# A change to a kernel

A Trainium2 kernel in raw Bass. Each change is traced through the code before it is run; then its result is given, and at the end why.

## The inputs

From the reference program:

~~~python
kernel_name = 'mk_early_fusion_d2_tok_img256_r4_790c99'
~~~

The reference program's inputs, by name, type and shape:

~~~text
x: float32 [64, 64, 64, 4]
txt: float32 [64, 32, 64]
L0_tok_W: float32 [128, 4]
L0_tok_b: float32 [128]
L0_attn_Win: float32 [64, 64]
L0_attn_bin_: float32 [64]
L0_attn_Wout: float32 [64, 64]
L0_attn_bout: float32 [64]
L0_attn_A: float32 [4, 64, 64]
L0_attn_Bm: float32 [4, 64, 64]
L0_attn_Cm: float32 [4, 64, 64]
L0_attn_Dm: float32 [4, 64, 64]
L0_ffn_gate_w: float32 [64, 16]
L0_ffn_gate_b: float32 [16]
L0_ffn_w1: float32 [16, 64, 128]
L0_ffn_b1: float32 [16, 128]
L0_ffn_w2: float32 [16, 128, 64]
L0_ffn_b2: float32 [16, 64]
L0_ffn_gamma: float32 [64]
L0_ffn_beta: float32 [64]
L1_attn_Wq: float32 [64, 512]
L1_attn_bq: float32 [512]
L1_attn_Wk: float32 [64, 512]
L1_attn_bk: float32 [512]
L1_attn_Wv: float32 [64, 512]
L1_attn_bv: float32 [512]
L1_attn_Wu: float32 [512, 64]
L1_attn_bu: float32 [64]
L1_ffn_U_i: float32 [64, 64]
L1_ffn_V_i: float32 [64, 64]
L1_ffn_b_i: float32 [64]
L1_ffn_U_f: float32 [64, 64]
L1_ffn_V_f: float32 [64, 64]
L1_ffn_b_f: float32 [64]
L1_ffn_U_c: float32 [64, 64]
L1_ffn_V_c: float32 [64, 64]
L1_ffn_b_c: float32 [64]
L1_ffn_U_o: float32 [64, 64]
L1_ffn_V_o: float32 [64, 64]
L1_ffn_b_o: float32 [64]
~~~

## The kernel

This version passes the check below. Parts that the changes do not touch are left out, as marked.

~~~python
from contextlib import ExitStack
import concourse.bass as bass
from concourse import mybir
F32 = mybir.dt.float32
F32R = mybir.dt.float32r
BF16 = mybir.dt.bfloat16
ALU = mybir.AluOpType
ACT = mybir.ActivationFunctionType
AX_X = mybir.AxisListType.X
def early_fusion(nc, x, txt, tok_W, tok_b, Win, bin_, Wout, bout, A, Bm, Cm, Dm,
                 gate_w, gate_b, w1, b1, w2, b2, gamma, beta,
                 Wq, bq, Wk, bk, Wv, bv, Wu, bu,
                 U_i, V_i, b_i, U_c, V_c, b_c, U_o, V_o, b_o, out, UPTO=99):
    NB, TX, D, NF = x.shape
    TT = txt.shape[1]
    T = TX + TT
    NM = T // 2
    NK = NM // 2
    TOK = T * NB
    L = A.shape[0]
    HD = tok_W.shape[0]
    E, _, F = w1.shape
    NH = Wq.shape[1] // D
    NP = NH // 2
    EPS = 1e-5
    NEG = -1e30
    CH = 8
    NC = NM // CH
    KC = 4
    NJ = NK // KC
    QM = 4
    NQ = NM // QM
    GB = 4
    NG = NB // GB
    WBW = T // 2 + T - 1
    assert NB == 64 and D == 64 and F == 128 and T % 4 == 0 and NK % KC == 0
    with ExitStack() as ctx:
        def sb(name, shape, dt=F32):
            return ctx.enter_context(nc.sbuf_tensor(name, shape, dt))
        def sem(name):
            return ctx.enter_context(nc.semaphore(name))
        H = sb("H", [128, NM, D])
        X = sb("X", [128, NM, D])
        UT = sb("UT", [128, NK, 2, D])
        UF = sb("UF", [128, NK, 128])
        Y1 = sb("Y1", [128, NM * D])
        Y2 = sb("Y2", [128, NM * D])
        XC = sb("XC", [128, NM * D])
        BIG = sb("BIG", [128, 32 * D * NF])
        XS = sb("XS", [128, TOK], F32R)
# ... lines 51 to 66 left out
        BB = sb("BB", [D, L, 2, D])
        WQKh = sb("WQKh", [128, 2, NH * D], F32R)
        WQKl = sb("WQKl", [128, 2, NH * D], F32R)
        WB = sb("WB", [128, L, WBW + 1])
# ... lines 71 to 100 left out
        UIO = sb("UIO", [D + 1, 128])
        UG = sb("UG", [D + 1, 128])
        VIO = sb("VIO", [D, 128])
        VG = sb("VG", [D, 128])
        sems = {}
        def S(name):
            if name not in sems:
                sems[name] = sem(name)
            return sems[name]
        PS = ctx.enter_context(nc.psum_tensor("PS", [128, 8, 512], F32))
        W1s = Y1[:, 0:E * F].rearrange("p (e f) -> p e f", e=E)
        WQs = Y1[:, E * F:E * F + 2 * NH * D].rearrange("p (a c) -> p a c", a=2)
        GPT = UT[:, :, :, :].rearrange("p k h d -> p (k h d)").bitcast(BF16)[:, 0:NM * 3 * E]
        GP = UF[:, :, :].rearrange("p k c -> p (k c)").bitcast(BF16)
        PSb = PS[:, :, :].bitcast(BF16)
        MO = BIG[:, 0:TOK]
        Rb = Y2[:, 0:2048].rearrange("p (a c) -> p a c", a=4)
        Hb = XC[:, 0:2048].rearrange("p (a c) -> p a c", a=4)
        XF = BIG[0:D + 1, 0:TOK]
        AO = BIG[0:D, 0:TOK]
        QK = [t.rearrange("p (a c) -> p a c", a=2 * NP) for t in (UT[:, :, :, :].rearrange("p k h d -> p (k h d)"),
                                                                  UF[:, :, :].rearrange("p k c -> p (k c)"))]
        Pb = Y1[0:T, 0:4 * NH * T].rearrange("p (n a h j) -> p n a h j", n=4, a=2, h=NP)
        XT = XC[0:T, NP * GB * T:NP * GB * T + 2 * GB * D].rearrange("p (n b d) -> p n b d", n=2, b=GB)
        PT = Y2[0:T, 0:2 * NH * T].rearrange("p (n a c) -> p n a c", n=2, a=2)
# ... lines 126 to 129 left out
        TC = UTf[:, 256:320]
        Cb = UTf[0:D, 320:448].rearrange("p (a c) -> p a c", a=2)
        HC = UTf[0:D, 448:512]
        HB = UTf[0:D, 512:768].rearrange("p (a c) -> p a c", a=4)
        Yt = Y1[:, :].rearrange("p (m d) -> p m d", d=D)
        Xr = BIG[:, :].rearrange("p (m c) -> p m c", c=D * NF)
        def halves(t):
            return t[:, :, :].rearrange("p (k h) d -> p k h d", h=2)
        def view_km(t):
            return t[:, :, :].rearrange("p (h k) d -> p k h d", h=2)
        def ssm_scale(pool, l, j):
            n = l * NJ + j
            sj = slice(j * KC * 2, (j + 1) * KC * 2)
            pool.wait_ge(S("s_v"), n + 1)
            pool.tensor_tensor(st[:, 3, sj], st[:, 2, sj], mhalf[:, 0:KC * 2], ALU.pow).then_inc(S("s_r"), 1)
            pool.wait_ge(S("s_r"), n + 1)
            pool.tensor_tensor(ssm_cols(UT, j).rearrange("p (a d) -> p a d", d=D),
                               XC[:, j * 512:j * 512 + 512].rearrange("p (a d) -> p a d", d=D),
                               st[:, 3, sj].unsqueeze(2).to_broadcast([128, KC * 2, D]), ALU.mult).then_inc(S("s_un"), 1)
        def ssm_cols(t, j):
            return t[:, j * KC:(j + 1) * KC, :, :].rearrange("p k h d -> p (k h d)")
        def ln_dve(dve, p, src, ready):
            def front(c):
                n = p * NC + c + 1
                sc = slice(c * CH, (c + 1) * CH)
                ready(c)
                dve.tensor_reduce(st[:, 0, sc], src[:, sc, :], AX_X, ALU.add).then_inc(S("ln_s"), 1)
                dve.wait_ge(S("ln_s"), n)
                dve.tensor_scalar(st[:, 1, sc], st[:, 0, sc], -1.0 / D, None, ALU.mult).then_inc(S("ln_m"), 1)
                dve.wait_ge(S("ln_m"), n)
                dve.tensor_tensor(XC[:, c * 512:c * 512 + 512].rearrange("p (a d) -> p a d", d=D), src[:, sc, :],
                                  st[:, 1, sc].unsqueeze(2).to_broadcast([128, CH, D]), ALU.add).then_inc(S("ln_c"), 1)
            def back(c):
                n = p * NC + c + 1
                sc = slice(c * CH, (c + 1) * CH)
                dve.wait_ge(S("ln_q"), n)
                dve.tensor_reduce(st[:, 2, sc], Y2[:, c * 512:c * 512 + 512].rearrange("p (a d) -> p a d", d=D),
                                  AX_X, ALU.add).then_inc(S("ln_v0"), 1)
                dve.wait_ge(S("ln_v0"), n)
                dve.tensor_scalar(st[:, 2, sc], st[:, 2, sc], 1.0 / D, EPS, ALU.mult, ALU.add).then_inc(S("ln_v"), 1)
# ... lines 170 to 174 left out
        def ln_act(act, p):
            for c in range(NC):
                act.wait_ge(S("ln_c"), p * NC + c + 1)
                act.activation(Y2[:, c * 512:c * 512 + 512], XC[:, c * 512:c * 512 + 512], ACT.Square).then_inc(S("ln_q"), 1)
        def ln_pool(pool, p, dst, gamma_too=False):
            for c in range(NC):
                n = p * NC + c + 1
                sc = slice(c * CH, (c + 1) * CH)
                pool.wait_ge(S("ln_v"), n)
                pool.tensor_tensor(st[:, 3, sc], st[:, 2, sc], mhalf[:, 0:CH], ALU.pow).then_inc(S("ln_r"), 1)
                pool.wait_ge(S("ln_r"), n)
                pool.tensor_tensor(dst(c), XC[:, c * 512:c * 512 + 512].rearrange("p (a d) -> p a d", d=D),
                                   st[:, 3, sc].unsqueeze(2).to_broadcast([128, CH, D]), ALU.mult).then_inc(S("ln_o"), 1)
                if gamma_too:
                    pool.wait_ge(S("ln_o"), n)
                    pool.tensor_tensor(dst(c), dst(c), gam[:, :].unsqueeze(1).to_broadcast([128, CH, D]), ALU.mult).then_inc(S("f_g"), 1)
        def xcol(c, f):
            v = Xr[:, c * CH:(c + 1) * CH, :].rearrange("p m (i f) -> p (m i) f", f=NF)
            return v[:, :, f]
        def bank4(b):
            return PS[:, b, :].rearrange("p (k c) -> p k c", k=KC)
        def grant(eng, name, n):
            for _ in range(n):
                eng.nop().then_inc(S(name), 1)
        def XSp():
            return XS[:, :].rearrange("p (m a c) -> p m a c", a=2, c=128)
        def xs_pe(pe, r, lnp):
            for c in range(NC):
                pe.wait_ge(S("ln_o"), lnp * NC + c + 1)
                if c >= 2 or r:
                    pe.wait_ge(S("xs_l"), 2 * (r * NC + c - 1))
                for k in range(4):
                    last = pe.transpose(PS[:, 4 + c % 2, k * 128:k * 128 + 128],
                                        X[:, c * CH + 2 * k:c * CH + 2 * k + 2, :].rearrange("p m d -> p (m d)"), ident[:, :])
                last.then_inc(S("xs_tp"), 1)
        def xs_act(act, r):
            for c in range(NC):
                act.wait_ge(S("xs_tp"), r * NC + c + 1)
                for a in range(2):
                    act.activation(XSp()[0:64, 4 * c:4 * c + 4, a, :], bank4(4 + c % 2)[64 * a:64 * a + 64], ACT.Copy).then_inc(S("xs_h"), 1)
        def xs_dve(dve, r):
            for c in range(NC):
                for a in range(2):
                    dve.wait_ge(S("xs_h"), 2 * (r * NC + c) + a + 1)
                    dve.tensor_tensor(XSp()[64:128, 4 * c:4 * c + 4, a, :], bank4(4 + c % 2)[64 * a:64 * a + 64],
                                      XSp()[0:64, 4 * c:4 * c + 4, a, :].bitcast(F32), ALU.subtract).then_inc(S("xs_l"), 1)
        def has(d, k, first, drain):
            return not (first and k < d) and not (drain and k >= d)
        DRAIN = 4
        def att_loop(eng, step):
            for k in range(8):
                step(0, k, first=True)
            with eng.Fori(1, NB // 8 - 1) as i:
                for k in range(8):
                    step(i, k)
            for k in range(8):
                step(NB // 8 - 1, k, last=True)
            for k in range(DRAIN):
                step(NB // 8, k, drain=True)
        block = ctx.enter_context(nc.Block())
        @block.sync
        def _(sp):
# ... lines 237 to 263 left out
            sp.dma_start(Wus[:, :, :], Wu.rearrange("(c p) o -> p c o", p=128)).then_inc(S("ld_at"), 16)
            for dst, lo, hi in ((UIO, (U_i, b_i), (U_o, b_o)), (UG, (U_c, b_c), (U_c, b_c)), (VIO, (V_i, None), (V_o, None)),
                                (VG, (V_c, None), (V_c, None))):
                for h, (w, b) in enumerate((lo, hi)):
                    sp.dma_start(dst[0:D, 64 * h:64 * h + 64], w).then_inc(S("ld_ls"), 16)
                    if b is not None:
                        sp.dma_start(dst[D:D + 1, 64 * h:64 * h + 64], b.rearrange("(a n) -> a n", a=1)).then_inc(S("ld_ls"), 16)
            for t, v, n in ((gbr, gate_b, E), (gam, gamma, D), (bet, beta, D)):
# ... lines 272 to 275 left out
            with sp.Fori(0, T // 4) as i:
                sp.wait_ge(S("l_out"), 2 * i + 2)
                for h in range(2):
                    sp.dma_start(ov[h, :, bass.ds(2 * i, 2), :], X[64 * h:64 * h + 64, bass.ds(2 * i, 2), :]).then_inc(S("st"), 16)
            sp.wait_ge(S("st"), 16 * 2 * (T // 4))
        @block.gpsimd
        def _(pool):
            done = {}
            def seq(ins, name):
                done[name] = done.get(name, 0) + 1
                ins.then_inc(S(name), 1)
                pool.wait_ge(S(name), done[name])
# ... lines 288 to 315 left out
            if UPTO > 2:
                for i, (w, h, lo) in enumerate(((W1s, W1h, W1l), (WQs, WQKh, WQKl), (GWs, GWh, GWl))):
                    pool.wait_ge(S("whi"), i + 1)
                    seq(pool.tensor_tensor(lo[:, :, :] if i < 2 else lo[:, :], w[:, :, :] if i < 2 else w[:, :],
                                       (h[:, :, :] if i < 2 else h[:, :]).bitcast(F32), ALU.subtract), "wlo")
                pool.wait_ge(S("ld_at"), 16 * 6)
                pool.wait_ge(S("ld_ls"), 16 * 12)
                for t, f in ((bqk[:, 0, :], D ** -0.5), (UIO[:, :], 0.5), (VIO[:, :], 0.25), (VG[:, :], 0.5)):
                    seq(pool.tensor_scalar(t, t, f, None, ALU.mult), "wsc")
                pool.wait_ge(S("ld_moe"), 16 * 8)
# ... lines 326 to 333 left out
            with pool.Fori(0, L) as l:
                for j in range(NJ):
                    n = l * NJ + j
                    sl = slice(j * 512, j * 512 + 512)
                    pool.wait_ge(S("s_gelu"), n + 1)
                    pool.tensor_tensor(Y1[:, sl], Y2[:, sl], ssm_cols(UT, j), ALU.add).then_inc(S("s_y"), 1)
# ... lines 340 to 356 left out
            def step(i, k, first=False, last=False, drain=False):
                B = 8 * i + k
                if not has(1, k, first, drain):
                    return
                pool.wait_ge(S("a_rv"), B)
                Pn = Pb[:, (k - 1) % 4, :, :, :].rearrange("p a h j -> p (a h) j")
                pool.tensor_tensor(Pn, Pn, am[:, (k - 1) % 4, 3, :].unsqueeze(2).to_broadcast([T, NH, T]), ALU.mult).then_inc(S("a_pn"), 1)
# ... lines 364 to 369 left out
        def _(act):
# ... lines 371 to 375 left out
            for s in range(2):
                r = slice(64 * s, 64 * s + 64)
                act.dma_start(bds[r, 0, r], Win).then_inc(S("ld_bd"), 16)
                act.dma_start(bds[r, 1:L + 1, r], Dm.rearrange("l o i -> o l i")).then_inc(S("ld_bd"), 16)
# ... lines 380 to 383 left out
            for i in range(nsq + 1):
                act.wait_ge(S("p_kry"), i + 1)
                nxt = (Am if i == 0 else (Am2 if i % 2 else Am))
                act.activation(nxt[:, 1, :, :], PS[0:D, 1, 0:L * D].rearrange("p (l m) -> p l m", l=L), ACT.Copy).then_inc(S("p_at"), 1)
            act.wait_ge(S("p_wm"), 1)
# ... lines 389 to 401 left out
            with act.Fori(0, L) as l:
                for w in range(NJ + 3):
                    if w < NJ:
                        sl = slice(w * 512, w * 512 + 512)
                        act.wait_ge(S("s_y1"), l * NJ + w + 1)
                        act.activation(Y2[:, sl], Y1[:, sl], ACT.Gelu).then_inc(S("s_gelu"), 1)
                    if 0 <= w - 1 < NJ:
                        j = w - 1
                        sl = slice(j * 512, j * 512 + 512)
                        act.wait_ge(S("s_c"), l * NJ + j + 1)
                        act.activation(Y2[:, sl], XC[:, sl], ACT.Square).then_inc(S("s_q"), 1)
# ... lines 413 to 443 left out
            def q_evac(g, par, tile):
                sc, bi = (D ** -0.5, bqk[:, 0, tile:tile + 1]) if tile < NP else (1.0, bqk[:, 1, tile - NP:tile - NP + 1])
                act.wait_ge(S("a_q"), 2 * NP * g + tile + 1)
                act.activation(QK[par][:, tile, :], PS[:, tile % 2, 0:GB * T], ACT.Identity, bias=bi, scale=sc).then_inc(S("q_ev"), 1)
            def step(i, k, first=False, last=False, drain=False):
                B, g, bb = 8 * i + k, 2 * i + k // 4, k % 4
                if not drain and not (last and k >= 4):
                    if bb == 0 and not (first and k == 0):
                        act.wait_ge(S("a_s"), 4 * g)
                    q_evac(g + 1, (k // 4 + 1) % 2, 2 * bb)
                    q_evac(g + 1, (k // 4 + 1) % 2, 2 * bb + 1)
                if bb == 0 and not drain:
                    act.wait_ge(S("a_xt"), g + 1)
                    if not first:
                        act.wait_ge(S("a_z"), 4 * g - 4)
                    act.activation(XT[:, (k // 4) % 2, :, :], PS[0:T, 1, 0:GB * D].rearrange("p (b d) -> p b d", d=D), ACT.Copy).then_inc(S("xt_ev"), 1)
                if has(2, k, first, drain):
                    act.wait_ge(S("a_t"), B - 1)
                    if has(4, k, first, False):
                        act.wait_ge(S("a_z"), B - 3)
                    act.activation(PT[:, k % 2, :, :], PS[0:T, 6:8, 0:NP * T], ACT.Copy).then_inc(S("pt_ev"), 1)
                if has(3, k, first, drain):
                    zg, zb = (k - 3) // 4, (k - 3) % 4
                    act.wait_ge(S("a_z"), B - 2)
                    if zb == 0 and not first:
                        act.wait_ge(S("a_o"), 2 * i + zg - 1)
                    act.activation(Zg[zg % 2][:, :, zb, :], PS[:, 0, 0:NP * T].rearrange("p (h c) -> p h c", h=NP), ACT.Copy).then_inc(S("z_ev"), 1)
                if bb == 3 and not (first and k < 4):
                    act.wait_ge(S("a_o"), g)
                    o = AO.rearrange("p (t b) -> p b t", b=NB)[:, bass.ds(g * GB - GB, GB), :]
                    ps = PS[0:D, 1, 0:GB * T].rearrange("p (b t) -> p b t", b=GB)
                    act.activation(o[:, :, 1:T], ps[:, :, 1:T], ACT.Identity, bias=bus[:, 1:2]).then_inc(S("o_ev"), 1)
                    act.activation(o[:, :, 0:1], ps[:, :, 0:1], ACT.Identity, bias=bus[:, 0:1]).then_inc(S("o_ev"), 1)
                if not drain:
                    act.wait_ge(S("a_sub"), B + 1)
                    Pn = Pb[:, k % 4, :, :, :].rearrange("p a h j -> p (a h j)")
# ... lines 480 to 487 left out
            for q in range(NQ):
                act.wait_ge(S("x_tp"), q + 1)
                act.activation(XF[0:D, q * 512:(q + 1) * 512], PS[0:D, q % 2, :], ACT.Copy).then_inc(S("x_f"), 1)
            def gates(i, u, first=False):
                t = 4 * i + u
                act.wait_ge(S("l_v"), t + 1)
                act.activation(Tb[:, u % 2, :], PS[:, 2 + u % 2, 0:128], ACT.Tanh).then_inc(S("l_t"), 1)
                act.wait_ge(S("l_c"), t + 1)
                act.activation(TC[64:128, :], Cb[:, 1, :], ACT.Tanh).then_inc(S("l_tc"), 1)
# ... lines 497 to 502 left out
        def _(dve):
# ... lines 504 to 514 left out
            for i in range(nsq + 1):
# ... lines 516 to 519 left out
                if i < nsq:
                    nxt = Am2 if (i + 1) % 2 else Am
                    dve.tensor_copy(nxt[:, 0, :, :], PS[0:D, 2, 0:L * D].rearrange("p (l m) -> p l m", l=L)).then_inc(S("p_am"), 1)
            dve.wait_ge(S("p_w"), 1)
# ... lines 524 to 534 left out
            def ready(c):
                if c < TX // 2 // CH:
                    dve.wait_ge(S("tokf"), (NF - 1) * (c + 1))
                else:
                    dve.wait_ge(S("ld_txt"), 32)
            ln_dve(dve, 0, H, ready)
# ... lines 541 to 558 left out
            with dve.Fori(0, L) as l:
# ... lines 560 to 564 left out
                def back(j):
                    n = l * NJ + j + 1
                    sj = slice(j * KC * 2, (j + 1) * KC * 2)
                    dve.wait_ge(S("s_q"), n)
                    dve.tensor_reduce(st[:, 2, sj], Y2[:, j * 512:j * 512 + 512].rearrange("p (a d) -> p a d", d=D),
                                      AX_X, ALU.add).then_inc(S("s_v0"), 1)
                    dve.wait_ge(S("s_v0"), n)
                    dve.tensor_scalar(st[:, 2, sj], st[:, 2, sj], lnab[:, bass.ds(l, 1), 0], lnab[:, bass.ds(l, 1), 1],
                                      ALU.mult, ALU.add).then_inc(S("s_v"), 1)
                for w in range(NJ + 2):
# ... lines 575 to 580 left out
                    if 0 <= w - 1 < NJ:
                        j = w - 1
                        n = l * NJ + j + 1
                        sj = slice(j * KC * 2, (j + 1) * KC * 2)
                        y = Y1[:, j * 512:j * 512 + 512].rearrange("p (a d) -> p a d", d=D)
                        dve.wait_ge(S("s_y"), n)
# ... lines 587 to 608 left out
            def link(ins):
                nch[0] += 1
                ins.then_inc(S("gchain"), 1)
                dve.wait_ge(S("gchain"), nch[0])
            def g3(i):
                return Y1[:, NM * E * i:NM * E * (i + 1)].rearrange("p (m e) -> p m e", e=E)
            def bm(i):
                return gs[:, i, :].unsqueeze(2).to_broadcast([128, NM, E])
            revb = rev[:, :].unsqueeze(1).to_broadcast([128, NM, E])
            LG, SC, K1, K2 = g3(0), g3(1), g3(2), g3(3)
            dve.wait_ge(S("ld_moe"), 16 * 8)
            dve.wait_ge(S("rev"), E)
            for h, (a, b) in enumerate(((0, 32), (32, NM))):
                dve.wait_ge(S("gt_mm"), h + 1)
                link(dve.tensor_tensor(LG[:, a:b, :], PS[:, h, 0:(b - a) * E].rearrange("p (m e) -> p m e", e=E),
                                       gbr[:, :].unsqueeze(1).to_broadcast([128, b - a, E]), ALU.add))
            for r, K in ((0, K1), (1, K2)):
                link(dve.tensor_reduce(gs[:, r, :], LG, AX_X, ALU.max))
                link(dve.tensor_tensor(SC, LG, bm(r), ALU.is_equal))
                link(dve.tensor_tensor(SC, SC, revb, ALU.mult))
                link(dve.tensor_reduce(gs[:, 2, :], SC, AX_X, ALU.max))
                link(dve.tensor_tensor(K, revb, bm(2), ALU.is_equal))
                if r == 0:
                    link(dve.scalar_tensor_tensor(LG, K, -3e38, LG, ALU.mult, ALU.add))
            link(dve.tensor_tensor(gs[:, 3, :], gs[:, 1, :], gs[:, 0, :], ALU.subtract))
            dve.wait_ge(S("g_exp"), 1)
            link(dve.tensor_scalar(gs[:, 5, :], gs[:, 4, :], 1.0, None, ALU.add))
            link(dve.reciprocal(gs[:, 6, :], gs[:, 5, :]))
            link(dve.tensor_tensor(gs[:, 7, :], gs[:, 4, :], gs[:, 6, :], ALU.mult))
            link(dve.tensor_tensor(K1, K1, bm(6), ALU.mult))
            link(dve.tensor_tensor(K2, K2, bm(7), ALU.mult))
            link(dve.tensor_tensor(LG, K1, K2, ALU.add))
            gp = GPT.rearrange("p (m g e) -> p m g e", g=3, e=E)
            link(dve.tensor_copy(gp[:, :, 0, :], LG))
            link(dve.tensor_tensor(SC, LG, gp[:, :, 0, :], ALU.subtract))
            link(dve.tensor_copy(gp[:, :, 1, :], SC))
            link(dve.tensor_tensor(K1, SC, gp[:, :, 1, :], ALU.subtract))
            dve.tensor_copy(gp[:, :, 2, :], K1).then_inc(S("g_gp"), 1)
            with dve.Fori(0, NQ // 2) as i:
                for qq in range(2):
                    for e in range(E):
                        n = i * 2 * E + qq * E + e
                        dve.wait_ge(S("m_r"), n + 5)
                        dve.wait_ge(S("m_g"), n + 1)
                        dve.wait_ge(S("m_d"), n + 1)
                        dve.tensor_tensor(Hb[:, e % 4, :], PS[:, 4 + e % 2, :], Rb[:, e % 4, :], ALU.mult).then_inc(S("m_h"), 1)
            def moe_sum(c):
                for q in (2 * c, 2 * c + 1):
                    dve.wait_ge(S("mo_tp"), q + 1)
                    ps = PS[:, 4 + q % 2, :].rearrange("p (m a d) -> p m a d", a=2, d=D)
                    y = Yt[:, q * QM:(q + 1) * QM, :]
                    dve.tensor_tensor(y, ps[:, :, 0, :], X[:, q * QM:(q + 1) * QM, :], ALU.add).then_inc(S("mo_y"), 1)
                    dve.wait_ge(S("mo_y"), 2 * q + 1)
                    dve.tensor_tensor(y, ps[:, :, 1, :], y, ALU.add).then_inc(S("mo_y"), 1)
                dve.wait_ge(S("mo_y"), 4 * c + 4)
            if UPTO <= 3:
                dve.wait_ge(S("m_mo"), 2 + NQ)
                return
            dve.wait_ge(S("hb"), 2)
            ln_dve(dve, 2, Yt, moe_sum)
            def residual(c):
                sc = slice(c * CH, (c + 1) * CH)
                dve.wait_ge(S("f_g"), c + 1)
                dve.tensor_tensor(H[:, sc, :], H[:, sc, :], X[:, sc, :], ALU.add).then_inc(S("f_h"), 1)
                dve.wait_ge(S("f_h"), c + 1)
            ln_dve(dve, 3, H, residual)
            xs_dve(dve, 1)
            if UPTO <= 4:
                return
            xsb = XS[:, :].rearrange("p (t b) -> p b t", b=NB)
            def step(i, k, first=False, last=False, drain=False):
                B, g, bb = 8 * i + k, 2 * i + k // 4, k % 4
                stage = bb == 0 and not drain and not (last and k >= 4)
                if stage and not (first and k == 0):
                    dve.wait_ge(S("a_xt"), g)
                    dve.wait_ge(S("a_q"), 2 * NP * g)
                if has(1, k, first, drain):
                    s1 = am[:, (k - 1) % 4, :, :]
                    dve.wait_ge(S("a_e"), B)
                    dve.tensor_reduce(s1[:, 1, :], Pb[:, (k - 1) % 4, :, :, :].rearrange("p a h j -> p (a h) j"),
                                      AX_X, ALU.add).then_inc(S("a_sm"), 1)
                    dve.wait_ge(S("a_sm"), B)
                    dve.reciprocal(s1[:, 2, :], s1[:, 1, :]).then_inc(S("a_rc"), 1)
                    dve.wait_ge(S("a_rc"), B)
                    dve.tensor_scalar(s1[:, 3, :], s1[:, 2, :], valid[:, 0:1], None, ALU.mult).then_inc(S("a_rv"), 1)
                if drain:
                    return
                ps = PS[0:T, 2 + 2 * (k % 2):4 + 2 * (k % 2), 0:NP * T].rearrange("p a (h j) -> p a h j", h=NP)
                dve.wait_ge(S("a_s"), B + 1)
                dve.tensor_reduce(am[:, k % 4, 0, :], ps, AX_X, ALU.max).then_inc(S("a_mx"), 1)
                if stage:
                    dve.tensor_copy(XSg[:, (k // 4 + 1) % 2, :, :], xsb[:, bass.ds(GB * g + GB, GB), :]).then_inc(S("a_st"), 1)
                dve.wait_ge(S("a_mx"), B + 1)
                if not (first and k < 4):
                    dve.wait_ge(S("a_t"), B - 3)
                mx = am[:, k % 4, 0, :].rearrange("p (a h) -> p a h", a=2)
                for a in range(2):
                    dve.tensor_tensor(Pb[:, k % 4, a, :, :], ps[:, a, :, :], mx[:, a, :].unsqueeze(2).to_broadcast([T, NP, T]),
                                      ALU.subtract).then_inc(S("a_sub%d" % a if a == 0 else "a_sub"), 1)
            dve.wait_ge(S("mask"), 4)
            dve.wait_ge(S("xs_l"), 4 * NC)
            dve.tensor_copy(XSg[:, 0, :, :], xsb[:, 0:GB, :]).then_inc(S("a_st"), 1)
            att_loop(dve, step)
            if UPTO <= 5:
                dve.wait_ge(S("o_ev"), 2 * NG)
                return
            def att_residual(c):
                dve.wait_ge(S("ao_tp"), c + 1)
                hc = H[:, c * CH:(c + 1) * CH, :]
                dve.tensor_tensor(hc, hc, PS[:, 4 + c % 2, :].rearrange("p (m d) -> p m d", d=D), ALU.add).then_inc(S("a_h"), 1)
                dve.wait_ge(S("a_h"), c + 1)
            ln_dve(dve, 4, H, att_residual)
            def cell(i, u, first=False):
                t = 4 * i + u
                tb = Tb[:, u % 2, :]
                dve.wait_ge(S("l_t"), t + 1)
                dve.scalar_tensor_tensor(Cb[:, 0, :], tb[0:64, 0:64], 1.0, tb[0:64, 64:128], ALU.add, ALU.mult).then_inc(S("l_a"), 1)
                dve.wait_ge(S("l_a"), t + 1)
                if first and u == 0:
                    dve.tensor_scalar(Cb[:, 1, :], Cb[:, 0, :], 0.5, None, ALU.mult).then_inc(S("l_c"), 1)
                else:
                    dve.wait_ge(S("l_hc"), t)
                    dve.scalar_tensor_tensor(Cb[:, 1, :], Cb[:, 0, :], 0.5, HC[:, :], ALU.mult, ALU.add).then_inc(S("l_c"), 1)
                dve.wait_ge(S("l_tc"), t + 1)
                if not (first and u < 4) and u % 2 == 0:
                    dve.wait_ge(S("l_tp"), 2 * i + u // 2 - 1)
                dve.scalar_tensor_tensor(HB[:, u, :], tb[64:128, 0:64], 1.0, TC[64:128, :], ALU.add, ALU.mult).then_inc(S("l_h"), 1)
                dve.wait_ge(S("l_h"), t + 1)
                dve.scalar_tensor_tensor(HC[:, :], HB[:, u, :], 0.5, Cb[:, 1, :], ALU.mult, ALU.mult).then_inc(S("l_hc"), 1)
                if u % 2 == 0 and not (first and u == 0):
                    output(2 * i + u // 2 - 1, (u // 2 - 1) % 2)
            def output(m, par):
                dve.wait_ge(S("l_tp"), m + 1)
                dve.scalar_tensor_tensor(X[:, bass.ds(m, 1), :].rearrange("p a d -> p (a d)"), PS[:, 4 + par, 0:D], 0.5,
                                         H[:, bass.ds(m, 1), :].rearrange("p a d -> p (a d)"), ALU.mult, ALU.add).then_inc(S("l_out"), 1)
            for u in range(4):
                cell(0, u, first=True)
            with dve.Fori(1, T // 4) as i:
                for u in range(4):
                    cell(i, u)
            output(NM - 1, 1)
        @block.tensor
        def _(pe):
            pe.wait_ge(S("cst"), 1)
            pe.wait_ge(S("ld_tok"), 32)
            pe.matmul(PS[:, 0, 0:NF + 1], o128[:, :], wtok[:, :], start=True, stop=True).then_inc(S("p_wmps"), 1)
            pe.wait_ge(S("ident"), 1)
            pe.wait_ge(S("ld_a"), 64)
            for l in range(L):
                last = pe.transpose(PS[0:D, 1, l * D:l * D + D], Am[:, 0, l, :], ident[0:D, 0:D])
            last.then_inc(S("p_kry"), 1)
            pe.wait_ge(S("cst"), 2)
            for l in range(L):
                last = pe.matmul(PS[0:D, 4, l:l + 1], Cs[:, l, :], cD[0:D, :], start=True, stop=True)
            last.then_inc(S("p_g0"), 1)
            pe.wait_ge(S("ld_bd"), 16 * 8)
            for h in range(2):
                for a in range(3):
                    last = pe.transpose(PS[:, 2 + h, a * 128:a * 128 + 128], bds[:, 3 * h + a, :], ident[:, :])
                last.then_inc(S("p_bd"), 1)
            nsq = (T - 1).bit_length() - 1
            pe.wait_ge(S("p_bdt"), 2)
            pe.wait_ge(S("p_wm"), 1)
            for i in range(nsq + 1):
                m = 1 << i
                nm = min(m, T - m)
                cur = Am if i % 2 == 0 else Am2
                pe.wait_ge(S("p_gk"), i + 1)
                if i:
                    pe.wait_ge(S("p_am"), i)
                pe.wait_ge(S("p_at"), i + 1)
                for l in range(L):
                    last = pe.matmul(PS[0:D, 0, l * nm:l * nm + nm], cur[:, 0, l, :], Gk[:, l, 0:nm], start=True, stop=True)
                if i < nsq:
                    for l in range(L):
                        pe.matmul(PS[0:D, 2, l * D:l * D + D], cur[:, 1, l, :], cur[:, 0, l, :], start=True, stop=True)
                    for l in range(L):
                        last = pe.matmul(PS[0:D, 1, l * D:l * D + D], cur[:, 0, l, :], cur[:, 1, l, :], start=True, stop=True)
                last.then_inc(S("p_kry"), 1)
            pe.wait_ge(S("p_gk"), nsq + 2)
            for l in range(L):
                last = pe.matmul(PS[:, 3, l * T:l * T + T], BB[:, l, :, :].rearrange("p a b -> p (a b)"), Gk[:, l, :], start=True, stop=True)
            last.then_inc(S("p_w"), 1)
            if UPTO <= 1:
                return
            if UPTO > 2:
                pe.wait_ge(S("ld_moe"), 16 * 8)
                pe.transpose(PS[:, 7, 0:E], b1s[:, :], ident[0:E, 0:E]).then_inc(S("p_b1"), 1)
            xk = halves(X)
            for j in range(NJ):
                pe.wait_ge(S("ln_o"), NC)
                if j >= 2:
                    pe.wait_ge(S("w_x"), j - 1)
                for k in range(KC):
                    last = pe.transpose(PS[:, 4 + j % 2, k * 128:k * 128 + 128], xk[:, j * KC + k, :, :].rearrange("p h d -> p (h d)"), ident[:, :])
                last.then_inc(S("w_tp"), 1)
                if j == 0:
                    pe.wait_ge(S("p_gk"), nsq + 2)
            for j in range(NJ):
                pe.wait_ge(S("w_x"), j + 1)
                if j >= 3:
                    pe.wait_ge(S("w_u"), j - 2)
                for k in range(KC):
                    last = pe.matmul(PS[:, j % 3, k * 128:k * 128 + 128], UF[:, j * KC + k, :], bdt[:, 0, :], start=True, stop=True)
                last.then_inc(S("w_mm"), 1)
            for j in range(NJ):
                pe.wait_ge(S("w_u"), j + 1)
                if j < 2:
                    pe.wait_ge(S("w_x"), NJ - 1 + j)
                if j >= 2:
                    pe.wait_ge(S("s_uf"), j - 1)
                for k in range(KC):
                    last = pe.transpose(PS[:, 4 + j % 2, k * 128:k * 128 + 128], UT[:, j * KC + k, :, :].rearrange("p h d -> p (h d)"), ident[:, :])
                last.then_inc(S("s_tp"), 1)
            pe.wait_ge(S("p_wb"), 2)
            with pe.Fori(0, L) as l:
                for tt in range(T // 2):
                    if tt % (2 * KC) == 0:
                        pe.wait_ge(S("s_uf"), l * NJ + tt // (2 * KC) + 1)
                    o = T // 2 - 1 - tt
                    last = pe.matmul(PS[0:64, 6, 0:T], UF[:, tt // 2, 64 * (tt % 2):64 * (tt % 2) + 64],
                                     WB[:, bass.ds(l, 1), o:o + T].rearrange("p a t -> p (a t)"), start=(tt == 0), stop=(tt == T // 2 - 1))
                last.then_inc(S("s_cps"), 1)
                for j in range(NJ):
                    if j >= 3:
                        pe.wait_ge(S("s_y1"), l * NJ + j - 2)
                    for k in range(KC):
                        last = pe.matmul(PS[:, j % 3, k * 128:k * 128 + 128], UF[:, j * KC + k, :],
                                         bdt[:, bass.ds(l + 1, 1), :].rearrange("p a t -> p (a t)"), start=True, stop=True)
                    last.then_inc(S("s_du"), 1)
                for j in range(NJ):
                    pe.wait_ge(S("s_un"), l * NJ + j + 1)
                    pe.wait_ge(S("s_uf"), l * NJ + NJ + j - 1)
                    for k in range(KC):
                        last = pe.transpose(PS[:, 4 + j % 2, k * 128:k * 128 + 128], UT[:, j * KC + k, :, :].rearrange("p h d -> p (h d)"), ident[:, :])
                    last.then_inc(S("s_tp"), 1)
            if UPTO <= 2:
                return
            for j in range(NJ):
                pe.wait_ge(S("s_uf"), L * NJ + j + 1)
                if j < 3:
                    pe.wait_ge(S("s_y1"), L * NJ - 2 + j)
                else:
                    pe.wait_ge(S("o_h"), j - 2)
                for k in range(KC):
# ... lines 854 to 861 left out
            for c in range(NP):
                for a in range(2):
                    r = slice(64 * a, 64 * a + 64)
                    pe.matmul(PS[r, 6, c * D:(c + 1) * D], WvT[r, c, :], Wus[r, c, :], start=True, stop=True)
            for c in range(NP):
# ... lines 867 to 870 left out
            for m in range(NM):
                if m % CH == 0:
                    pe.wait_ge(S("xs_l"), 2 * (m // CH) + 2)
                o = PS[:, m // 32, (m % 32) * E:(m % 32 + 1) * E]
                pe.matmul(o, XS[:, m * 128:(m + 1) * 128], GWh[:, :], start=True, stop=False)
                last = pe.matmul(o, XS[:, m * 128:(m + 1) * 128], GWl[:, :], start=False, stop=True)
                if m in (31, NM - 1):
                    last.then_inc(S("gt_mm"), 1)
# ... lines 879 to 896 left out
            with pe.Fori(0, NQ // 2) as i:
                for qq in range(2):
                    col = i * 1024 + qq * 512
                    acc = PS[:, 6 + qq, :]
                    def down(e):
                        pe.wait_ge(S("m_h"), i * 2 * E + qq * E + e + 5)
                        pe.matmul(acc[64 * (e % 2):64 * (e % 2) + 64], w2s[:, e, :], Hb[:, e % 4, :],
                                  start=False, stop=(e >= E - 2)).then_inc(S("m_d"), 1)
                    for e in range(E):
                        n = i * 2 * E + qq * E + e
# ... lines 907 to 909 left out
                        pe.wait_ge(S("m_r"), n + 1)
                        pe.matmul(PS[:, e % 4, :], W1h[:, e, :], XS[:, bass.ds(col, 512)], start=True, stop=False)
                        pe.matmul(PS[:, e % 4, :], W1l[:, e, :], XS[:, bass.ds(col, 512)], start=False, stop=True).then_inc(S("m_z"), 1)
                        if e == 0:
                            for g in range(3):
                                pe.matmul(acc, b2p[:, g, :], GP[0:3 * E, bass.ds(col, 512)], start=(g == 0), stop=False)
                        pe.matmul(PS[:, 4 + e % 2, :], sel[:, e, :], GP[0:3 * E, bass.ds(col, 512)], start=True, stop=True).then_inc(S("m_g"), 1)
                        if e % 2 and e >= 3:
                            down(e - 3)
                            down(e - 2)
# ... lines 920 to 923 left out
            for q in range(NQ):
                pe.wait_ge(S("m_mo"), 2 + q + 1)
                if q >= 2:
                    pe.wait_ge(S("mo_y"), 2 * (q - 1))
                else:
                    pe.wait_ge(S("m_h"), 4 + NQ * E)
                for k in range(QM):
# ... lines 931 to 936 left out
            def q_tile(par, tile):
                W = (WQKh, WQKl)
                for a in range(2):
                    last = pe.matmul(PS[:, tile % 2, 0:GB * T], W[a][:, tile // NP, (tile % NP) * 128:(tile % NP + 1) * 128],
                                     XSg[:, par, :, :].rearrange("p b t -> p (b t)"), start=(a == 0), stop=(a == 1))
                last.then_inc(S("a_q"), 1)
            def step(i, k, first=False, last=False, drain=False):
                B, g, bb = 8 * i + k, 2 * i + k // 4, k % 4
                gp = (k // 4) % 2
                nq = 2 * NP
                if not drain:
                    if bb == 0:
                        pe.wait_ge(S("q_ev"), nq * g + nq)
                    if has(2, k, first, False):
                        pe.wait_ge(S("a_sub"), B - 1)
                    for a in range(2):
                        pe.matmul(PS[0:T, 2 + 2 * (k % 2) + a, 0:NP * T], identb[0:T, 0:T],
                                  mask[:, :, :].rearrange("p h j -> p (h j)"), start=True, stop=False)
                    for h in range(NP):
                        for a in range(2):
                            r = slice(64 * a, 64 * a + 64)
                            mm = pe.matmul(PS[0:T, 2 + 2 * (k % 2) + a, h * T:(h + 1) * T], QK[gp][r, h, bb * T:(bb + 1) * T],
                                           QK[gp][r, NP + h, bb * T:(bb + 1) * T], start=False, stop=(h == NP - 1))
                    mm.then_inc(S("a_s"), 1)
                nextq = not drain and not (last and k >= 4)
                if nextq:
                    if bb == 0:
                        pe.wait_ge(S("a_st"), g + 2)
                    if has(4, k, first, False):
                        pe.wait_ge(S("z_ev"), B - 3)
                    elif k:
                        pe.wait_ge(S("q_ev"), nq * (g + 1) + 2 * bb - 1)
                    q_tile(1 - gp, 2 * bb)
                    if bb == 0 and not (first and k < 8):
                        pe.wait_ge(S("o_ev"), 2 * g - 2)
                    if bb == 1:
                        pe.wait_ge(S("xt_ev"), g + 1)
                    if bb >= 2:
                        pe.wait_ge(S("q_ev"), nq * (g + 1) + 2 * bb)
                    q_tile(1 - gp, 2 * bb + 1)
                if bb == 0 and not drain:
                    if nextq:
                        pe.wait_ge(S("q_ev"), nq * (g + 1) + 2)
                    else:
                        pe.wait_ge(S("o_ev"), 2 * g - 2)
                    for b in range(GB):
                        mm = pe.matmul(PS[0:T, 1, b * D:(b + 1) * D], XSg[:, gp, b, :], ii[:, :], start=True, stop=True)
                    mm.then_inc(S("a_xt"), 1)
                if has(2, k, first, drain):
                    pe.wait_ge(S("a_pn"), B - 1)
                    if has(3, k, first, False):
                        pe.wait_ge(S("pt_ev"), B - 2)
                    for h in range(NP):
                        for a in range(2):
                            mm = pe.transpose(PS[0:T, 6 + a, h * T:(h + 1) * T], Pb[:, (k - 2) % 4, a, h, :], ident[0:T, 0:T])
                    mm.then_inc(S("a_t"), 1)
                if has(3, k, first, drain):
                    zg = (k - 3) // 4
                    pe.wait_ge(S("pt_ev"), B - 2)
                    if nextq:
                        pe.wait_ge(S("q_ev"), nq * (g + 1) + 2 * bb + 1)
                    elif has(4, k, first, False):
                        pe.wait_ge(S("z_ev"), B - 3)
                    for a in range(2):
                        mm = pe.matmul(PS[64 * a:64 * a + 64, 0, 0:NP * T], XT[:, zg % 2, (k - 3) % 4, :],
                                       PT[:, (k - 3) % 2, a, :], start=True, stop=True)
                    mm.then_inc(S("a_z"), 1)
                if bb == 3 and not (first and k < 4):
                    pe.wait_ge(S("z_ev"), 4 * g)
                    if nextq:
                        pe.wait_ge(S("q_ev"), nq * (g + 2))
                    elif not drain:
                        pe.wait_ge(S("xt_ev"), g + 1)
                    else:
                        pe.wait_ge(S("o_ev"), 2 * g - 2)
                    for h in range(NP):
                        mm = pe.matmul(PS[0:D, 1, 0:GB * T], NPt[:, h, :], Zg[1 - gp][:, h, :, :].rearrange("p b t -> p (b t)"),
                                       start=(h == 0), stop=(h == NP - 1))
                    mm.then_inc(S("a_o"), 1)
            pe.wait_ge(S("a_st"), 1)
            pe.wait_ge(S("wsc"), 4)
            pe.wait_ge(S("mask"), 4)
            pe.wait_ge(S("ii"), 2)
            pe.wait_ge(S("NPt"), 2)
            for tile in range(2 * NP):
                if tile >= 2:
                    pe.wait_ge(S("q_ev"), tile - 1)
                q_tile(0, tile)
            att_loop(pe, step)
            if UPTO <= 5:
                return
            for c in range(NC):
                pe.wait_ge(S("o_ev"), 2 * NG)
                if c >= 2:
                    pe.wait_ge(S("a_h"), c - 1)
                for k in range(CH):
                    m = c * CH + k
                    mm = pe.transpose(PS[:, 4 + c % 2, k * D:(k + 1) * D], BIG[0:D, m * 128:(m + 1) * 128], ident[0:D, 0:D])
                mm.then_inc(S("ao_tp"), 1)
            for q in range(NQ):
                pe.wait_ge(S("ln_o"), 4 * NC + q // 2 + 1)
                if q >= 2:
                    pe.wait_ge(S("x_f"), q - 1)
                for k in range(4):
                    mm = pe.transpose(PS[0:D, q % 2, k * 128:(k + 1) * 128], X[:, 4 * q + k, :], ident[:, :])
                mm.then_inc(S("x_tp"), 1)
            def gates_x(i, u, first=False):
                xt = XF[:, bass.ds(256 * i + 64 * u, 64)]
                bank = PS[:, 2 + u % 2, :]
                if not (first and u < 2):
                    pe.wait_ge(S("l_t"), 4 * i + u - 1)
                pe.matmul(bank[:, 0:64], UIO[:, :], xt, start=True, stop=False, skip_group_check=True)
                mm = pe.matmul(bank[:, 64:128], UG[:, :], xt, start=False, stop=(first and u == 0), skip_group_check=True)
                if first and u == 0:
                    mm.then_inc(S("l_v"), 1)
            def gates_h(i, u, first=False):
                bank = PS[:, 2 + u % 2, :]
                if u % 2 == 0 and not (first and u < 6):
                    pe.wait_ge(S("l_out"), 2 * i + u // 2 - 2)
                pe.wait_ge(S("l_h"), 4 * i + u)
                hp = HB[:, (u - 1) % 4, :]
                pe.matmul(bank[:, 0:64], VIO[:, :], hp, start=False, stop=True, skip_group_check=True)
                pe.matmul(bank[:, 64:128], VG[:, :], hp, start=False, stop=True, skip_group_check=True).then_inc(S("l_v"), 1)
                if u % 2 == 0:
                    out_tp((u // 2 - 1) % 2)
            def out_tp(par):
                pe.transpose(PS[:, 4 + par, 0:D], HB[:, 2 * par:2 * par + 2, :].rearrange("p a b -> p (a b)"), ident[0:D, 0:D]).then_inc(S("l_tp"), 1)
            pe.wait_ge(S("x_f"), NQ)
            pe.wait_ge(S("a_h"), NC)
            gates_x(0, 0, first=True)
            for u in range(1, 4):
                gates_x(0, u, first=True)
                gates_h(0, u, first=True)
            with pe.Fori(1, T // 4) as i:
                for u in range(4):
                    gates_x(i, u)
                    gates_h(i, u)
            pe.wait_ge(S("l_out"), NM - 2)
            pe.wait_ge(S("l_h"), T)
            out_tp(1)
_INS = ["x", "txt", "L0_tok_W", "L0_tok_b", "L0_attn_Win", "L0_attn_bin_", "L0_attn_Wout", "L0_attn_bout",
        "L0_attn_A", "L0_attn_Bm", "L0_attn_Cm", "L0_attn_Dm",
        "L0_ffn_gate_w", "L0_ffn_gate_b", "L0_ffn_w1", "L0_ffn_b1", "L0_ffn_w2", "L0_ffn_b2",
        "L0_ffn_gamma", "L0_ffn_beta",
        "L1_attn_Wq", "L1_attn_bq", "L1_attn_Wk", "L1_attn_bk", "L1_attn_Wv", "L1_attn_bv",
        "L1_attn_Wu", "L1_attn_bu",
        "L1_ffn_U_i", "L1_ffn_V_i", "L1_ffn_b_i", "L1_ffn_U_c", "L1_ffn_V_c", "L1_ffn_b_c",
        "L1_ffn_U_o", "L1_ffn_V_o", "L1_ffn_b_o"]
def kernel(**inputs):
    import numpy as np
    import concourse.bacc as bacc
    from concourse.bass_utils import run_bass_kernel_spmd
    nc = bacc.Bacc("TRN2", target_bir_lowering=False, num_devices=1)
    arrays, args = {}, []
    for name in _INS:
        a = np.ascontiguousarray(inputs[name])
        arrays["in_" + name] = a
        args.append(nc.dram_tensor("in_" + name, a.shape, mybir.dt.from_np(a.dtype), kind="ExternalInput").ap())
    b, tx, d, _ = inputs["x"].shape
    shape = (b, tx + inputs["txt"].shape[1], d)
    out = nc.dram_tensor("out_0", shape, F32, kind="ExternalOutput").ap()
    early_fusion(nc, *args, out)
    r = run_bass_kernel_spmd(nc, [arrays], core_ids=[0])
    return r.results[0]["out_0"]
~~~

## The check

Each version is built for the chip and then run in the instruction-level simulator with its race detector on. The run must end, and the outputs must be finite and agree with the reference within bounds. A version can fail by a data race, a semaphore race, a deadlock, NaN or inf, wrong values, a read of memory that it has not written, or a refusal by the build. The simulator fills memory that was never written with NaN and refuses most reads of bytes that still belong to an earlier tile. The race detector takes semaphore waits and drains, with what follows from them, as order. Queue order serves between TensorE's matmuls and transposes, except in the row-tile case below; on another engine it does not order a compute instruction's write after an earlier compute instruction's read, whatever the distance. It also counts as data races, when nothing orders them, two engines on one PSUM bank and 32-partition quadrant, reads included; two matmuls from different row tiles of one tiling mode into one bank and quadrant; and two Pool instructions in which different Q7 cores both read or both write the same 16 partitions, the cores being counted from each operand's start partition. A wait on an engine's compute instruction covers its earlier compute instructions. Most reads of SBUF or PSUM bytes last written under another tensor's name are refused, padding included.

## Change 1, to the kernel above

~~~diff
--- before.py
+++ after.py
@@ -721,6 +721,8 @@
             def cell(i, u, first=False):
                 t = 4 * i + u
                 tb = Tb[:, u % 2, :]
+                if not first and u % 2 == 0:
+                    dve.wait_ge(S("l_tp"), 2 * i + u // 2 - 1)
                 dve.wait_ge(S("l_t"), t + 1)
                 dve.scalar_tensor_tensor(Cb[:, 0, :], tb[0:64, 0:64], 1.0, tb[0:64, 64:128], ALU.add, ALU.mult).then_inc(S("l_a"), 1)
                 dve.wait_ge(S("l_a"), t + 1)
@@ -730,8 +732,6 @@
                     dve.wait_ge(S("l_hc"), t)
                     dve.scalar_tensor_tensor(Cb[:, 1, :], Cb[:, 0, :], 0.5, HC[:, :], ALU.mult, ALU.add).then_inc(S("l_c"), 1)
                 dve.wait_ge(S("l_tc"), t + 1)
-                if not (first and u < 4) and u % 2 == 0:
-                    dve.wait_ge(S("l_tp"), 2 * i + u // 2 - 1)
                 dve.scalar_tensor_tensor(HB[:, u, :], tb[64:128, 0:64], 1.0, TC[64:128, :], ALU.add, ALU.mult).then_inc(S("l_h"), 1)
                 dve.wait_ge(S("l_h"), t + 1)
                 dve.scalar_tensor_tensor(HC[:, :], HB[:, u, :], 0.5, Cb[:, 1, :], ALU.mult, ALU.mult).then_inc(S("l_hc"), 1)
@@ -1045,18 +1045,21 @@
                 bank = PS[:, 2 + u % 2, :]
                 if not (first and u < 2):
                     pe.wait_ge(S("l_t"), 4 * i + u - 1)
+                if u % 2 == 0 and not first:
+                    pe.wait_ge(S("l_out"), 2 * i + u // 2 - 2)
                 pe.matmul(bank[:, 0:64], UIO[:, :], xt, start=True, stop=False, skip_group_check=True)
-                mm = pe.matmul(bank[:, 64:128], UG[:, :], xt, start=False, stop=(first and u == 0), skip_group_check=True)
+                n = 128 if first and u < 2 else 64
+                mm = pe.matmul(bank[0:n, 64:128], UG[:, 0:n], xt, start=False, stop=(first and u == 0), skip_group_check=True)
                 if first and u == 0:
                     mm.then_inc(S("l_v"), 1)
             def gates_h(i, u, first=False):
                 bank = PS[:, 2 + u % 2, :]
-                if u % 2 == 0 and not (first and u < 6):
-                    pe.wait_ge(S("l_out"), 2 * i + u // 2 - 2)
                 pe.wait_ge(S("l_h"), 4 * i + u)
                 hp = HB[:, (u - 1) % 4, :]
-                pe.matmul(bank[:, 0:64], VIO[:, :], hp, start=False, stop=True, skip_group_check=True)
-                pe.matmul(bank[:, 64:128], VG[:, :], hp, start=False, stop=True, skip_group_check=True).then_inc(S("l_v"), 1)
+                for h in range(2):
+                    r = slice(64 * h, 64 * h + 64)
+                    pe.matmul(bank[r, 0:64], VIO[:, r], hp, start=False, stop=True, skip_group_check=True)
+                pe.matmul(bank[0:64, 64:128], VG[:, 0:64], hp, start=False, stop=True, skip_group_check=True).then_inc(S("l_v"), 1)
                 if u % 2 == 0:
                     out_tp((u // 2 - 1) % 2)
             def out_tp(par):
~~~

### Trace

1. The hunks, in the diff's order.
 - `cell` (Vector): for `not first` and even `u`, the wait `l_tp >= 2*i + u//2 - 1` now stands ahead of the `l_t` wait.
 - `cell`: the same wait leaves its place ahead of the `HB[:, u, :]` write. Its condition was `not (first and u < 4) and u % 2 == 0`.
 - `gates_x` (Tensor): gains the wait `l_out >= 2*i + u//2 - 2` for even `u`, `not first`. The `UG` matmul writes `bank[0:n, 64:128]` from `UG[:, 0:n]`, with n = 128 for first u = 0, 1 and 64 otherwise. Banks 2 and 3 are touched.
 - `gates_h` (Tensor): loses the `l_out` wait. `VIO` is split into two 64-column matmuls onto partitions 0:64 and 64:128, columns 0:64. `VG` is cut to partitions 0:64, columns 64:128, and still increments `l_v`.

2. Conditions of the moved waits. `u` runs 0 to 3 everywhere, so `first and u < 4` equals `first`, and `first and u < 6` does too. `for u in range(1, 4)` with `first=True` never waited before either. Both new conditions select the same trips with the same values.

3. Can the earlier `l_tp` wait block Vector? `out_tp` runs in `gates_h(i,u)` at even `u`, and after it the count is 2i+u/2 (first at u = 2: 1).
 - i=1, u=0 waits for 1. `cell(0,2)` had already called `output(0, 0)`, which waited `l_tp >= 1`.
 - i=1, u=2 waits for 2. `cell(1,0)` ended in `output(1, ...)`, which waited for 2.
 - In general `cell(i,u)` follows an `output(m)` with m = 2i+u/2-2, whose wait is m+1, the same number. The wait is already met at its new place on every trip, the last included.

4. Can the earlier `l_out` wait close a cycle? After `cell(i,u)`, even `u`, `l_out` is 2i+u/2.
 - `gates_x(1,0)` waits for 0, which is met.
 - `gates_x(1,2)` (t=6) waits for 1. That comes from `output(0,0)` in `cell(0,2)`, t=2. It needs `l_tp >= 1` from `gates_h(0,2)` and `l_v >= 3`, both issued before t=6.
 - `gates_x(2,0)` (t=8) waits for 2, given at the end of `cell(1,0)`, t=4.
 - The last trip has the same distance of four steps. Nothing needed lies behind the waiting instruction in Tensor's queue, so no cycle forms.

5. Does `out_tp` still have its guard? At `gates_h(i,u)` it writes output m = 2i+u/2-1 into bank `4 + par`. The earlier user of that bank is m-2, read by `output(m-2)`, which leaves `l_out` = m-1 = 2i+u/2-2. That is the value waited for in `gates_x(i,u)`, earlier on the same engine. `gates_x(i, u)` precedes `gates_h(i, u)` in both loops, so the guard holds.

6. Who reads what the narrowed matmuls no longer produce? ACT's `gates` reads `PS[:, 2 + u % 2, 0:128]` on all 128 partitions. `cell` then uses `tb[0:64, 0:64]`, `tb[0:64, 64:128]` and `tb[64:128, 0:64]`. The square `tb[64:128, 64:128]` enters no printed expression. Its stale tanh therefore reaches no result.

7. Is that stale square written and finite when ACT reads it?
 - t=0: `n = 128 if first and u < 2 else 64` gives 128, so bank 2 has the full square.
 - t=1: n = 128 again, and bank 3 has it.
 - t=2: n = 64; bank 2's upper square keeps the t=0 values. t=3 keeps bank 3's t=1 values.
 - Middle and last trips use banks 2 and 3 alternately, with no other printed writer there.
 The start=True matmul on `UIO` clears the bits of the whole bank over four quadrants. The Trainium skill's PSUM page states that only bits are cleared and unwritten bytes keep readable old data. The square is finite and written under the name `PS`.

8. Accumulation bits at t=2, bank 2. `UIO` has start=True and M=128: it clears the bank's bits on all quadrants and sets columns 0:64. `UG` with start=False, partitions 0:64, finds columns 64:128 clear and overwrites. `VIO` low half adds on quadrants 0 and 1, columns 0:64, and the high half adds on quadrants 2 and 3. `VG` adds on quadrants 0 and 1, columns 64:128, where `UG` set the bits. Each needed element gets exactly one x part and one h part. At t=1, `UG` covers 128 partitions and `VG` adds only below; the upper extra is unused.

9. Are the values equal? `VIO[:, r]` with r = 0:64 holds `V_i` and with 64:128 holds `V_o`; the output rows match those columns. `VG` and `UG` hold the same cell weights in both halves, so columns 0:64 are sufficient for `tb[0:64, 64:128]`. Scaling of `VG` and `VIO` happens in the `wsc` lines over whole tensors and is unchanged.

10. Operand legality. `VIO[:, 64:128]` has K=64 at row 0, M=64, with output starting at partition 64: tile position (0, 64). The tensor page lets the column tile follow the output's start at 0/32/64/96 and the row from the SBUF start. `UG[:, 0:64]` has K=65 from partition 0 and M=64 to partition 0, so it needs a full-height row tile with 64 columns, the shape that the `down` matmul uses. The stationary column counts and the output partition counts agree, and the moving operand is 64 columns wide, under one bank.

11. Do row tiles conflict? `UIO` and `UG` have K=65; `VIO` and `VG` have K=64. All start at row 0. No two of these are different row tiles of one tiling mode, so Tensor queue order serves for the shared banks and quadrants, as the check words it.

12. Bank conflicts with ACT. `l_v` rises on the `VG` matmul, the last of the group; the check says a wait covers the engine's earlier instructions, so the `VIO` high half is covered too. One increment per t remains (t=0 from `UG`), so `l_v >= t + 1` counts as before. The next write to that bank is in `gates_x(t+2)` after `l_t >= t+1`, which is ACT's read at t. That closes the conflict on each trip.

13. `HB` reuse. `cell` writes `HB[:, u, :]` after `l_t >= t+1`, which follows `l_v >= t+1` from `gates_h(t)`. The Tensor readers of the old contents are `gates_h(t-3)` and the `out_tp` of that pair, at the latest in `gates_h(t-2)`; all precede that `VG` in the queue. Both `VIO` halves of t-3 are covered equally.

14. Weighing. No count, address or guard was found broken. The riskiest new access is ACT's read of partitions 64:128, columns 64:128, of banks 2 and 3 from t=2 onward. The line `n = 128 if first and u < 2 else 64` closes it by filling both banks once. The forecast is a run that ends with correct values, with a small remainder for a tile-position rule of the builder.

Verdict before the run: it passes the check (chance of passing: 88 in 100).

### Result

The version passed the check.

## Why change 1 passed

A near version was refused by the build:

~~~text
AssertionError: matmul with a register-addressed operand needs every operand at partition 0; out starts at partition 64
  line 1103, in kernel: early_fusion(nc, *args, out)
  line 750, in early_fusion: @block.tensor
  line 1077, in _: gates_x(i, u)
  line 1052, in gates_x: pe.matmul(bank[r, 0:64], UIO[:, r], xt, start=(h == 0), stop=False, skip_group_check=True)
~~~

From that version to this one:

~~~diff
--- before.py
+++ after.py
@@ -1048,7 +1048,5 @@
                 if u % 2 == 0 and not first:
                     pe.wait_ge(S("l_out"), 2 * i + u // 2 - 2)
-                for h in range(2):
-                    r = slice(64 * h, 64 * h + 64)
-                    pe.matmul(bank[r, 0:64], UIO[:, r], xt, start=(h == 0), stop=False, skip_group_check=True)
+                pe.matmul(bank[:, 0:64], UIO[:, :], xt, start=True, stop=False, skip_group_check=True)
                 n = 128 if first and u < 2 else 64
                 mm = pe.matmul(bank[0:n, 64:128], UG[:, 0:n], xt, start=False, stop=(first and u == 0), skip_group_check=True)
~~~

The change could most easily have broken by writing partitions 64:128 from a matmul whose address sits in a register. In the loop over `i`, `xt = XF[:, bass.ds(256 * i + 64 * u, 64)]` is such an operand. The near version gave it `bank[r, 0:64]` with `r` = 64:128, and the build refused it: "matmul with a register-addressed operand needs every operand at partition 0; out starts at partition 64". That rule comes from the message.

This version keeps `pe.matmul(bank[:, 0:64], UIO[:, :], xt, ...)` whole, and the narrowed `UG` writes `bank[0:n, 64:128]`, so both outputs start at partition 0. The split `VIO` does write `bank[r, 0:64]` at partition 64, but its operand `HB[:, (u - 1) % 4, :]` has a Python index, so the rule does not apply.

The square at partitions 64:128, columns 64:128 is no longer rewritten from t=2. `n = 128 if first and u < 2 else 64` fills it once in banks 2 and 3, a `start=True` matmul clears bits and not data (skill, PSUM page), and `cell` never uses that part of `tb`. The moved waits keep their values and still precede the accesses they guard.

On a chip. No chip run of this version is shown, and a pass in the simulator leaves that open.

The trace in hindsight. Steps 3, 4 and 5 recount correctly: the moved `l_tp` wait equals the earlier `output` wait of m+1, and `gates_x(1,2)` waits for 1 and `gates_x(2,0)` for 2. Steps 7 and 8 decide the values. Step 10 tested the partition-64 output of `VIO` only as a tile position and did not ask whether an operand is register-addressed, which is the rule the near version met. The pass settles the closing doubt about a "tile-position rule of the builder" for these matmuls. Step 6 rests on printed lines of `gates` and `cell`; lines 497 to 502 are left out.

To carry over. When a matmul is split so that an output starts at partition 64, check whether any of its operands is addressed through a loop register, such as `bass.ds` of a `Fori` variable; here the build allowed the split only for the statically indexed `HB` operand.
